# A change to a kernel

A Trainium2 kernel in raw Bass. Each change is traced through the code before it is run; then its result is given, and at the end why.

## The inputs

The reference program's inputs, by name, type and shape:

~~~text
L0_attn_a_x: float32 [16, 256, 128]
L0_attn_a_Wq: float32 [128, 128]
L0_attn_a_bq: float32 [128]
L0_attn_a_Wk: float32 [128, 128]
L0_attn_a_bk: float32 [128]
L0_attn_a_Wv: float32 [128, 128]
L0_attn_a_bv: float32 [128]
L0_attn_a_W1: float32 [128, 128]
L0_attn_a_b1: float32 [128]
L0_attn_a_W2: float32 [512, 128]
L0_attn_a_b2: float32 [512]
L0_attn_a_W3: float32 [128, 512]
L0_attn_a_b3: float32 [128]
L0_attn_b_Wq: float32 [128, 128]
L0_attn_b_bq: float32 [128]
L0_attn_b_Wk: float32 [2, 128, 128]
L0_attn_b_bk: float32 [2, 128]
L0_attn_b_Wv: float32 [2, 128, 128]
L0_attn_b_bv: float32 [2, 128]
L0_attn_b_Wo: float32 [128, 128]
L0_attn_b_bo: float32 [128]
L0_attn_b_ln_g: float32 [128]
L0_attn_b_ln_b: float32 [128]
L0_ffn_router_w: float32 [8, 128]
L0_ffn_w1: float32 [8, 512, 128]
L0_ffn_w2: float32 [8, 128, 512]
L1_attn_a_in_proj_w: float32 [512, 128]
L1_attn_a_conv_w: float32 [256, 1, 4]
L1_attn_a_x_proj_w: float32 [96, 256]
L1_attn_a_dt_proj_w: float32 [256, 64]
L1_attn_a_dt_proj_b: float32 [256]
L1_attn_a_A_log: float32 [256, 16]
L1_attn_a_D: float32 [256]
L1_attn_a_out_proj_w: float32 [128, 256]
L1_attn_b_W_qkv: float32 [128, 384]
L1_attn_b_W_proj: float32 [128, 128]
L1_attn_b_b_proj: float32 [128]
L1_attn_b_lambda_q1: float32 [4]
L1_attn_b_lambda_k1: float32 [4]
L1_attn_b_lambda_q2: float32 [4]
L1_attn_b_lambda_k2: float32 [4]
L1_attn_b_subln_w: float32 [8]
L1_ffn_Wg: float32 [128, 8]
L1_ffn_W1: float32 [8, 128, 256]
L1_ffn_W2: float32 [8, 256, 128]
L2_attn_a_W_in: float32 [512, 128]
L2_attn_a_W_x: float32 [34, 256]
L2_attn_a_W_dt: float32 [256, 1]
L2_attn_a_b_dt: float32 [256]
L2_attn_a_A_log: float32 [256, 16]
L2_attn_a_B_bias: float32 [16]
L2_attn_a_C_bias: float32 [16]
L2_attn_a_B_norm_w: float32 [16]
L2_attn_a_C_norm_w: float32 [16]
L2_attn_a_rope_freqs: float32 [8]
L2_attn_a_D: float32 [256]
L2_attn_a_W_out: float32 [128, 256]
L2_attn_b_W_Q: float32 [128, 1024]
L2_attn_b_W_K: float32 [128, 1024]
L2_attn_b_W_V: float32 [128, 1024]
L2_attn_b_gn_weight: float32 [128]
L2_attn_b_gn_bias: float32 [128]
L2_ffn_signatures_raw: float32 [64, 128]
L2_ffn_knot_values: float32 [8]
L2_ffn_temperature: float32 [1]
L2_ffn_compress_w1: float32 [128, 32]
L2_ffn_compress_b1: float32 [32]
L2_ffn_compress_w2: float32 [32, 2]
L2_ffn_compress_b2: float32 [2]
L2_ffn_spline_w1: float32 [64, 2, 16]
L2_ffn_spline_b1: float32 [64, 16]
L2_ffn_spline_w2: float32 [64, 16, 1]
L2_ffn_spline_b2: float32 [64, 1]
L2_ffn_directions: float32 [64, 128]
L2_ffn_norm_gamma: float32 [128]
L2_ffn_norm_beta: float32 [128]
L2_ffn_output_scale: float32 [1]
L3_attn_a_q_w: float32 [128, 128]
L3_attn_a_kv_w: float32 [16, 128]
L3_attn_a_proj_w: float32 [128, 128]
L3_attn_a_proj_b: float32 [128]
L3_attn_b_Wq: float32 [128, 128]
L3_attn_b_bq: float32 [128]
L3_attn_b_Wk: float32 [128, 128]
L3_attn_b_bk: float32 [128]
L3_attn_b_Wv: float32 [128, 128]
L3_attn_b_bv: float32 [128]
L3_attn_b_Wo: float32 [128, 128]
L3_attn_b_bo: float32 [128]
L3_attn_b_g1: float32 [128]
L3_attn_b_be1: float32 [128]
L3_attn_b_W1: float32 [128, 512]
L3_attn_b_b1: float32 [512]
L3_attn_b_W2: float32 [512, 128]
L3_attn_b_b2: float32 [128]
L3_attn_b_g2: float32 [128]
L3_attn_b_be2: float32 [128]
L3_ffn_router_w: float32 [8, 128]
L3_ffn_router_b: float32 [8]
L3_ffn_w1: float32 [8, 1024, 128]
L3_ffn_b1: float32 [8, 1024]
L3_ffn_w2: float32 [8, 128, 512]
L3_ffn_b2: float32 [8, 128]
~~~

## The kernel

This version passes the check below. Parts that the changes do not touch are left out, as marked.

~~~python
from contextlib import ExitStack
import numpy as np
import concourse.bass as bass
from concourse import mybir
F32 = mybir.dt.float32
BF16 = mybir.dt.bfloat16
U32 = mybir.dt.uint32
I32 = mybir.dt.int32
ALU = mybir.AluOpType
ACT = mybir.ActivationFunctionType
AX = mybir.AxisListType
P = 128
BATCH, SEQ, D = 16, 256, 128
TOKENS = BATCH * SEQ
TILES = TOKENS // P
GT = 4
GROUP = GT * P
GROUPS = TILES // GT
BPG = GROUP // SEQ
TPB = SEQ // P
LN_EPS = 1e-5
class Scope:
# ... lines 23 to 30 left out
    def sb(self, name, shape, dt=F32):
        return self.stack.enter_context(self.nc.sbuf_tensor(f"{self.name}_{name}", shape, dt))
    def ps(self, name, shape, dt=F32):
        return self.stack.enter_context(self.nc.psum_tensor(f"{self.name}_{name}", shape, dt))
    def two(self, name, shape):
        return [self.sb(f"{name}{m}", shape) for m in range(2)]
    def two_ps(self, name, shape):
        return [self.ps(f"{name}{m}", shape) for m in range(2)]
    def sem(self, name):
        self.sems.append(self.stack.enter_context(self.nc.semaphore(f"{self.name}_{name}")))
        return self.sems[-1]
    def clear(self):
        for sem in self.sems:
# ... lines 44 to 47 left out
class Core:
    def __init__(self, nc, dram):
        self.nc, self.dram = nc, dram
        self.stack = ExitStack()
        self.bufs = {}
        self.loads_started = 0
    def keep(self, name, shape, dt=F32):
        self.bufs[name] = self.stack.enter_context(self.nc.sbuf_tensor(name, shape, dt))
        return self.bufs[name]
def flat(ap):
    return ap.rearrange("p a n -> p (a n)")
def tile(buf, t):
    return flat(buf[:, bass.ds(t, 1), :])
def load_all(nc, k, weights):
    with Scope(nc, "load") as s:
        loaded, cleared = s.sem("loaded"), s.sem("cleared")
# ... lines 64 to 66 left out
        def _(sp):
            n = 0
            sp.dma_start(k.X[:], k.dram["x"]).then_inc(loaded, 16)
            for name in weights:
                sp.dma_start(k.bufs[name][:], k.dram[name]).then_inc(loaded, 16)
# ... lines 72 to 80 left out
        def _(dve):
            nc.vector.memset(k.PICK[:], 0.0).then_inc(cleared, 1)
            nc.vector.memset(k.ones[:], 1.0)
            nc.vector.memset(k.ones_row[:], 1.0)
def start_expert_load(nc, k, step):
    k.loads_started += 2
    layer = step[:2].upper()
    with Scope(nc, f"{step}_load{k.loads_started}") as s:
        block = s.block()
        @block.sync
        def _(sp):
            for buf, name in ((k.up, "w1"), (k.down, "w2")):
                src = k.dram[f"{layer}_ffn_{name}"]
                sp.dma_start(buf[:, 0:src.shape[1]], src).then_inc(k.weights_landed, 16)
# ... lines 95 to 112 left out
def layer_norm(nc, k, name, project=None, n_out=0, keep_rows=False, loads=(), keep_cols=True):
    with Scope(nc, name) as s:
# ... lines 115 to 121 left out
        turned = [s.ps(f"turned{i}", [P, GROUP]) for i in range(2)]
        proj = [s.ps(f"proj{i}", [P, 512]) for i in range(2)]
# ... lines 124 to 131 left out
        def _(sp):
            for buf, src, loaded in loads:
                sp.dma_start(buf, src).then_inc(loaded, 16)
        @block.vector
        def _(dve):
# ... lines 137 to 153 left out
            with dve.Fori(0, GROUPS // 2) as pair:
# ... lines 155 to 165 left out
        if keep_rows:
            @block.gpsimd
            def _(pool):
                pool.sem_inc(rows_kept, 2)
                with pool.Fori(0, GROUPS // 2) as pair:
# ... lines 171 to 174 left out
        def _(pe):
            pe.sem_inc(rows_free, 2)
            with pe.Fori(0, GROUPS // 2) as pair:
                g = pair * 2
                for i in range(2):
                    pe.wait_ge(rows_ready, g + (i + 1))
                    pe.wait_ge(turned_free, g + (i + 1))
                    for j in range(GT):
                        last = nc.tensor.transpose(turned[i][:, j * P:(j + 1) * P], rows[i][:, j, :], k.ident[:])
# ... lines 184 to 195 left out
        def _(act):
# ... lines 197 to 199 left out
            with act.Fori(0, GROUPS // 2) as pair:
                g = pair * 2
                for i in range(2):
                    act.wait_ge(turned_ready, g + (i + 1))
                    act.sem_inc(rows_free, 1)
                    xnt = k.XNT[:, bass.ds(g * GROUP + i * GROUP, GROUP)]
                    if project is not None:
                        copied = nc.scalar.copy(cols[i][:], turned[i][:])
                        copied.then_inc(cols_ready if keep_cols else turned_free, 1)
                    if keep_cols:
                        nc.scalar.copy(xnt, turned[i][:]).then_inc(turned_free, 1)
                if project is not None:
                    for i in range(2):
# ... lines 213 to 234 stand in the diff
        shifted = s.sb("shifted", [P, TILES, 8])
        e = s.sb("e", [P, TILES, 8])
        keep = k.KEEP
        top = s.sb("top", [P, TILES])
        total = s.sb("total", [P, TILES])
        shift_ready, exp_ready = s.sem("shift_ready"), s.sem("exp_ready")
        block = s.block()
        logits = k.LOG[:, :, 0:8]
        def per_tile(ap):
            return ap.rearrange("p (t a) -> p t a", a=1).to_broadcast([P, TILES, 8])
        @block.vector
        def _(dve):
            if bias is not None:
                nc.vector.tensor_tensor(logits, logits, bias[:].rearrange("p (a e) -> p a e", a=1)
# ... lines 249 to 257 stand in the diff
                nc.vector.tensor_tensor(e[:], e[:], keep[:], ALU.mult)
                dve.drain()
            nc.vector.tensor_reduce(total[:], e[:], AX.X, ALU.add)
            dve.drain()
            nc.vector.reciprocal(total[:], total[:])
            dve.drain()
# ... lines 264 to 270 stand in the diff
            act.wait_ge(shift_ready, 1)
            nc.scalar.activation(e[:], shifted[:], ACT.Exp).then_inc(exp_ready, 1)
def sparse_experts(nc, k, name, consts, choices, up_chunks, chunks, gated=False):
    HT = TILES // 2
    per_group = 10 if choices == 2 else 12
    NH = -(-(choices * HT + 7) // per_group) * per_group
    NT, NG = 2 * NH, 2 * NH // per_group
    UP = up_chunks * P
    before, carry, carry8, steps, tile_no = (consts[f"c_{n}"] for n in ("before", "carry16", "carry8", "steps", "tile_no"))
    with Scope(nc, name) as s:
        mask, incl, pos = s.sb("mask", [P, 2, 8, HT]), s.sb("incl", [P, 2, 8, HT]), s.sb("pos", [P, 2, 8, HT])
        reach, tiles, ends, base = s.sb("reach", [P, 16, HT]), s.sb("tiles", [P, 16]), s.sb("ends", [P, 16]), s.sb("base", [P, 16])
        high, low, total = s.sb("high", [P, TILES]), s.sb("low", [P, TILES]), s.sb("total", [P, TILES])
        slots = s.sb("slots", [P, 2, TILES], U32)
        own = s.sb("own", [P, 2, NH, 7])
        expert, expert_no = s.sb("expert", [P, NT]), s.sb("expert_no", [P, NT], U32)
        hit, gates = s.sb("hit", [P, 2, HT, 8]), s.sb("gates", [P, 2, TILES])
        grouped = lambda buf: buf.rearrange("p (j d) -> p j d", d=D)
        xin = [grouped(k.XNT[:, i * 12 * D:(i * 12 + per_group) * D]) for i in range(2)]
        yout = [grouped(flat(buf[:])[:, 0:per_group * D]) for buf in (k.LOG, k.PICK)]
# ... lines 291 to 295 left out
        if gated:
            biases = k.bufs["L3_ffn_b1"]
# ... lines 298 to 301 left out
        turned, down = s.two_ps("turned", [P, P]), s.two_ps("down", [P, D])
# ... lines 303 to 305 left out
        ranks = [s.ps(f"ranks{i}", [P, 256]) for i in range(2)] if not gated else [flat(up[i][:])[:, 0:256] for i in range(2)]
        ranks = [buf[:, 0:256] for buf in ranks]
# ... lines 308 to 313 left out
        turned_up, xt_ready, w1_ready, up_ready, shifted, silu_ready, hid_ready, down_ready, y_ready, added = (s.sem(n) for n in (
            "turned_up", "xt_ready", "w1_ready", "up_ready", "shifted", "silu_ready", "hid_ready", "down_ready", "y_ready", "added"))
# ... lines 316 to 332 left out
        def _(dve):
# ... lines 334 to 337 left out
            line = lambda buf: buf[:].rearrange("p h e t -> p (h e t)")
            nc.vector.tensor_tensor_scan(line(incl), carry[:], tile_ps, 0.0, ALU.mult, ALU.add)
            dve.drain()
            counts = incl[:].rearrange("p h e t -> p (h e) t")[:, :, HT - 1:HT].to_broadcast([P, 16, HT])
            nc.vector.tensor_tensor(reach[:], counts, steps[:].rearrange("p (a n) -> p a n", a=1).to_broadcast([P, 16, HT]), ALU.is_gt)
            nc.vector.tensor_tensor(line(pos), line(incl), tile_ps, ALU.subtract)
            dve.drain()
            nc.vector.tensor_reduce(tiles[:], reach[:], AX.X, ALU.add)
# ... lines 346 to 351 left out
            nc.vector.tensor_scalar(base[:], base[:], float(P), None, ALU.mult)
            dve.drain()
            by_expert = pos[:].rearrange("p h e t -> p (h e) t")
            nc.vector.tensor_tensor(by_expert, by_expert, base[:].rearrange("p (n a) -> p n a", a=1).to_broadcast([P, 16, HT]), ALU.add)
# ... lines 356 to 359 left out
            nc.vector.tensor_reduce(half_of(high[:]), by_token, AX.X, ALU.max)
            if choices == 2:
                nc.vector.tensor_reduce(half_of(total[:]), by_token, AX.X, ALU.add)
                dve.drain()
                nc.vector.tensor_tensor(low[:], total[:], high[:], ALU.subtract)
# ... lines 365 to 370 left out
            last_tile = ends[:].rearrange("p (h a e) -> p h a e", h=2, a=1)[:, :, :, 0:7].to_broadcast([P, 2, NH, 7])
            nc.vector.tensor_tensor(own[:], last_tile, tile_no[:, 0:NH].rearrange("p (h j e) -> p h j e", h=1, e=1).to_broadcast([P, 2, NH, 7]), ALU.is_le)
            dve.drain()
            nc.vector.tensor_reduce(expert[:].rearrange("p (h j) -> p h j", h=2), own[:], AX.X, ALU.add)
            dve.drain()
            nc.vector.tensor_copy(expert_no[:], expert[:]).then_inc(experts_ready, 1)
            gate = k.GATE[:].rearrange("p (h t) e -> p h t e", h=2)
            if choices == 2:
                for c, chosen in enumerate((low, high)):
                    nc.vector.tensor_tensor(hit[:], by_token, half_of(chosen[:]).rearrange("p h (t a) -> p h t a", a=1).to_broadcast([P, 2, HT, 8]), ALU.is_equal)
# ... lines 381 to 383 left out
                    nc.vector.tensor_reduce(half_of(gates[:, c, :]), hit[:], AX.X, ALU.add)
                    dve.drain()
            else:
                nc.vector.tensor_reduce(gates[:, 0, :], k.GATE[:], AX.X, ALU.add)
                dve.drain()
            def take_xt(j):
                dve.wait_ge(turned_up, j + 1)
                since(dve, up_ready, j - 2)
                nc.vector.tensor_copy(xt[j % 3][:], turned[j % 2][:]).then_inc(xt_ready, 1)
            def shift(j):
# ... lines 394 to 396 left out
                for n, (to, came) in enumerate(((shifted_b, up_b), (shifted_a, up))):
                    bias = biases[:, bass.ds(first + (1 - n) * chunks, chunks)].rearrange("p (c a) -> p c a", a=1).to_broadcast([P, chunks, P])
# ... lines 399 to 436 left out
        def _(act):
# ... lines 438 to 443 left out
            if gated:
                act.wait_ge(gates_up, 1)
                for h in range(2):
                    last = nc.scalar.copy(gates_t[:, h, :], turned[h][:])
# ... lines 448 to 467 left out
        def _(pool):
            if gated:
                nc.gpsimd.tensor_tensor(spread[:],
                                        k.bufs["L3_ffn_b2"][:].rearrange("p (a d) -> p a d", a=1).to_broadcast([P, HT, D]),
                                        k.bufs["c_own_tile"][:].rearrange("p (t a) -> p t a", a=1).to_broadcast([P, HT, D]),
# ... lines 473 to 488 left out
        def _(sp):
            def rows(bufs, g):
                h, g = divmod(g, NG // 2)
                return bufs[h][g * per_group * P:(g + 1) * per_group * P, :].rearrange("(j p) d -> p j d", p=P)
            def load(g):
                h = g // (NG // 2)
                sp.wait_ge(sent[h], 16 * (sent_start + choices * HT))
                since(sp, turned_up, (g - 1) * per_group)
# ... lines 497 to 505 left out
        def _(pe):
# ... lines 507 to 509 left out
            nc.tensor.matmul(ranks[1], k.ones[:], mask[:].rearrange("p h e t -> p (h e t)"), start=True, stop=True).then_inc(ranked, 1)
            if gated:
                for h in range(2):
                    last = nc.tensor.transpose(turned[h][:], k.GATE[:, h * HT:(h + 1) * HT, :].rearrange("p t e -> p (t e)"), k.ident[:])
# ... lines 514 to 524 left out
            def turn(j):
# ... lines 526 to 529 left out
                nc.tensor.transpose(turned[j % 2][:], xin[g % 2][:, i, :], k.ident[:]).then_inc(turned_up, 1)
# ... lines 531 to 558 left out
def sparse_consts(nc, k, s):
    landed = s.sem("consts_landed")
    shapes = [("c_before", [P, P]), ("c_carry16", [P, 256]), ("c_carry8", [P, 16]), ("c_steps", [P, 16]), ("c_tile_no", [P, 40])]
    bufs = {n: s.sb(n, shape) for n, shape in shapes}
    bufs["landed"], bufs["loads"] = landed, 16 * len(shapes)
    return bufs, [(bufs[n][:], k.dram[n], landed) for n, _ in shapes]
def l0_ffn(nc, k, name):
    with Scope(nc, name) as s:
        consts, loads = sparse_consts(nc, k, s)
        layer_norm(nc, k, name + "_ln", k.bufs["L0_ffn_router"], 8, keep_rows=True, loads=loads, keep_cols=False)
        softmax8(nc, k, name + "_gate", False)
        sparse_experts(nc, k, name + "_ffn", consts, 2, 4, 4)
def l3_ffn(nc, k, name):
    with Scope(nc, name) as s:
        consts, loads = sparse_consts(nc, k, s)
        layer_norm(nc, k, name + "_ln", k.bufs["L3_ffn_router"], 8, keep_rows=True, loads=loads, keep_cols=False)
        softmax8(nc, k, name + "_gate", True, k.bufs["L3_ffn_rb"])
# ... lines 576 to 595 stand in the diff
            return ap.rearrange("p (a t) -> p a t", a=1).to_broadcast([P, 8, TILES])
        def by_token(ap):
# ... lines 598 to 632 stand in the diff
            dve.drain()
            nc.vector.tensor_tensor(rank[:].rearrange("p e t -> p (e t)"), rank[:].rearrange("p e t -> p (e t)"), ties_tile[:], ALU.subtract)
            dve.drain()
            nc.vector.tensor_tensor(rank[:].rearrange("p e t -> p (e t)"), rank[:].rearrange("p e t -> p (e t)"), ties_before[:], ALU.add)
            dve.drain()
            nc.vector.tensor_tensor(cmp[:], rank[:], over_tiles(room[:]), ALU.is_lt)
            dve.drain()
            nc.vector.tensor_tensor(cmp[:], cmp[:], tie[:], ALU.mult)
            dve.drain()
            nc.vector.tensor_tensor(claim[:], claim[:], cmp[:], ALU.add)
            dve.drain()
            nc.vector.tensor_reduce(some[:], by_token(claim[:]), AX.X, ALU.max)
# ... lines 645 to 654 left out
            nc.vector.tensor_reduce(some[:], by_token(q[:]), AX.X, ALU.max)
            dve.drain()
            nc.vector.tensor_tensor(cmp[:], q[:], over_experts(some[:]), ALU.is_equal)
            dve.drain()
            nc.vector.tensor_tensor(cmp[:], cmp[:], weight[:], ALU.mult)
            dve.drain()
            nc.vector.tensor_reduce(some[:], by_token(cmp[:]), AX.X, ALU.max)
            dve.drain()
            nc.vector.tensor_tensor(cmp[:], cmp[:], over_experts(some[:]), ALU.is_equal)
            dve.drain()
            nc.vector.tensor_tensor(k.GATE[:], by_token(cmp[:]), by_token(p[:]), ALU.mult)
# ... lines 666 to 676 stand in the diff
            nc.tensor.matmul(ties_tile[:], k.ones[:], ties, start=True, stop=True).then_inc(ranked, 1)
def l1_ffn(nc, k, name):
    with Scope(nc, name) as s:
        consts, loads = sparse_consts(nc, k, s)
        layer_norm(nc, k, name + "_ln", k.bufs["L1_ffn_router"], 8, keep_rows=True, loads=loads, keep_cols=False)
        softmax8(nc, k, name + "_probs", None)
        claim_by_capacity(nc, k, name + "_claim")
        sparse_experts(nc, k, name + "_ffn", consts, 1, 2, 2)
# ... lines 685 to 691 left out
def per_row(ap, n):
    return ap.rearrange("p (m a) -> p m a", a=1).to_broadcast([P, ap.shape[1], n])
def l0_attn_a(nc, k, name):
    PAIRS = BATCH // 2
    with Scope(nc, name) as s:
# ... lines 697 to 699 left out
        loaded = s.sem("loaded")
        layer_norm(nc, k, name + "_ln", loads=[(w[n][:], k.dram[n], loaded) for n, _ in names])
# ... lines 702 to 706 left out
        proj, h2_ps = s.ps("proj", [P, TPB, 512]), s.ps("h2_ps", [P, 4, SEQ])
# ... lines 708 to 713 left out
        rooted, unit, turned, qk_ready = s.sem("rooted"), s.sem("unit"), s.sem("turned"), s.sem("qk_ready")
# ... lines 715 to 718 left out
        def over_phases(engine, step):
            step(0, None)
            with engine.Fori(0, PAIRS - 1) as pair:
# ... lines 722 to 727 left out
        def _(pe):
# ... lines 729 to 734 left out
            def turn(u, m):
                pe.wait_ge(unit, u + 1)
                for i in range(2):
                    for t in range(TPB):
                        last = nc.tensor.transpose(qkt_ps[m][:, i, t * P:(t + 1) * P], qkv[m][:, t, i * D:(i + 1) * D], k.ident[:])
                last.then_inc(turned, 1)
# ... lines 741 to 745 left out
            def mix(u, m):
                since(pe, mixed, u - m)
                pe.wait_ge(exped, u + 1)
                for kt in range(TPB):
                    nc.tensor.matmul(den_ps[m], k.ones[:], e[m][:, kt, :], start=(kt == 0), stop=(kt == TPB - 1))
# ... lines 751 to 801 left out
        def _(act):
# ... lines 803 to 807 left out
            def keep_qk(u, m):
                act.wait_ge(turned, u + 1)
# ... lines 810 to 844 left out
        def _(dve):
            def add_bias(u, m):
                dve.wait_ge(projected, u + 1)
                nc.vector.tensor_tensor(qkv[m][:], proj[:, :, 0:3 * D],
                                        w["L0a_bqkv"][:].rearrange("p (a n) -> p a n", a=1).to_broadcast([P, TPB, 3 * D]), ALU.add).then_inc(biased, 1)
# ... lines 850 to 852 left out
                nc.vector.tensor_reduce(norm[m][:], sq[m][:].rearrange("p t (i d) -> p (t i) d", d=D), AX.X, ALU.add).then_inc(squared, 1)
# ... lines 854 to 890 left out
def l0_attn_b(nc, k, name):
# ... lines 892 to 894 left out
    with Scope(nc, name) as s:
# ... lines 896 to 898 left out
        loaded = s.sem("loaded")
# ... lines 900 to 1026 left out
        def _(dve):
# ... lines 1028 to 1034 left out
            def square(u, m):
# ... lines 1036 to 1040 left out
                nc.vector.tensor_reduce(norm[m][:], sq[m][:].rearrange("p t (h d) -> p (t h) d", d=HD), AX.X, ALU.add).then_inc(squared, 1)
# ... lines 1042 to 1095 left out
def l3_attn_b(nc, k, name):
    HD, CH = 8, 4
    PAIRS = BATCH // 2
    with Scope(nc, name) as s:
# ... lines 1100 to 1104 left out
        loaded = s.sem("loaded")
# ... lines 1106 to 1276 left out
        def _(dve):
# ... lines 1278 to 1286 left out
            def square(u, m):
# ... lines 1288 to 1292 left out
                nc.vector.tensor_reduce(norm[m][:], sq[m][:].rearrange("p t (h d) -> p (t h) d", d=HD), AX.X, ALU.add).then_inc(squared, 1)
# ... lines 1294 to 1347 left out
def l3_attn_a(nc, k, name):
    H, HD, WIN = 16, 8, 32
# ... lines 1350 to 1352 left out
    with Scope(nc, name) as s:
# ... lines 1354 to 1356 left out
        loaded = s.sem("loaded")
# ... lines 1358 to 1361 left out
        p, top, den = s.two("p", [P, TPB * H, WIN]), s.sb("top", [P, TPB * H]), s.two("den", [P, TPB * H])
# ... lines 1363 to 1367 left out
        exped, turned, pt_ready, o_up, o_ready = s.sem("exped"), s.sem("turned"), s.sem("pt_ready"), s.sem("o_up"), s.sem("o_ready")
# ... lines 1369 to 1385 left out
        def _(pe):
            def turn_probs(u, m):
# ... lines 1388 to 1392 left out
                last.then_inc(turned, 1)
# ... lines 1394 to 1469 left out
        def _(act):
# ... lines 1471 to 1480 left out
            def step(i, par):
                if has(i):
                    act.wait_ge(turned, i + 1)
# ... lines 1484 to 1498 left out
        def _(dve):
# ... lines 1500 to 1505 left out
            def shift(u, m):
# ... lines 1507 to 1510 left out
                nc.vector.tensor_tensor(p[m][:], scores, per_row(top[:], WIN), ALU.subtract).then_inc(shifted, 1)
# ... lines 1512 to 1543 left out
ED, CHH, NST = 256, 2, 16
# ... lines 1545 to 1549 left out
        self.rest = s.sb("rest", [96, GROUP])
# ... lines 1551 to 1644 left out
def l1_attn_a(nc, k, name):
    R, TAPS = 64, 4
    with Scope(nc, name) as s:
# ... lines 1648 to 1651 left out
        loaded = s.sem("loaded")
# ... lines 1653 to 1739 left out
        def _(act):
# ... lines 1741 to 1748 left out
            def keep_bc(q):
                act.wait_ge(bc_up, q + 1)
                nc.scalar.copy(dt[:], aux[0:R, 0, :])
                nc.scalar.copy(scan.rest[0:2 * NST, :], aux[R:F, 0, :]).then_inc(bc_ready, 1)
# ... lines 1753 to 1843 left out
def l2_attn_a(nc, k, name):
# ... lines 1845 to 1851 left out
    with Scope(nc, name) as s:
# ... lines 1853 to 1857 left out
        loaded = s.sem("loaded")
# ... lines 1859 to 1867 left out
        ahead = s.sb("ahead", [P, CHH, BPG, SEQ])
# ... lines 1869 to 1876 left out
        delta_ready, sum_up, v_ready, turned = s.sem("delta_ready"), s.sem("sum_up"), s.sem("v_ready"), s.sem("turned")
# ... lines 1878 to 1882 left out
        def _(pe):
# ... lines 1884 to 1906 left out
            def sum_delta_turn(q, par):
# ... lines 1908 to 1912 left out
                nc.tensor.matmul(aux[0:BC, 1, :], w["c_quarter_turn"][:], v[:], start=True, stop=True).then_inc(turned, 1)
            def move_c(q):
                nc.tensor.matmul(aux[0:P - NST, 1, :], k.ident[0:BC, NST:P], bc, start=True, stop=True).then_inc(c_up, 1)
            def sum_cb(q):
                pe.wait_ge(cb_ready, q + 1)
                nc.tensor.matmul(aux[:, 1, :], k.ones[0:NST, :], cb, start=True, stop=True).then_inc(cb_up, 1)
# ... lines 1919 to 1963 left out
        def _(pool):
            nc.gpsimd.memset(ahead[:, :, :, SEQ - 1:SEQ], 0.0).then_inc(cleared, 1)
# ... lines 1966 to 2024 left out
        def _(dve):
# ... lines 2026 to 2075 left out
            def turn_bc(q, par):
                dve.wait_ge(turned, q + 1)
# ... lines 2078 to 2083 left out
            def multiply_cb(q):
                dve.wait_ge(c_up, q + 1)
                nc.vector.tensor_tensor(cb, scan.rest[0:NST, :], aux[0:NST, 1, :], ALU.mult).then_inc(cb_ready, 1)
# ... lines 2087 to 2159 left out
        loaded = s.sem("loaded")
# ... lines 2161 to 2304 left out
def l2_ffn(nc, k, name):
    NT, NC, KN = 64, 8, 8
    NS = NC + NT
    with Scope(nc, name + "_sig") as s:
        raw, q, low = s.sb("raw", [P, NT]), s.sb("q", [P, NT]), s.sb("low", [P, NT])
        loaded = s.sem("loaded")
        block = s.block()
        @block.sync
        def _(sp):
            sp.dma_start(raw[:], k.dram["L2f_sig"]).then_inc(loaded, 16)
# ... lines 2315 to 2333 left out
    with Scope(nc, name + "_pick") as s:
# ... lines 2335 to 2340 left out
        top, own, off = s.sb("top", [P, TILES]), s.sb("own", [P, TILES, NC]), s.sb("off", [P, TILES, NC])
        q = s.sb("q", [P, TILES, NT])
        loaded, temp_ready, over_ready, used = s.sem("loaded"), s.sem("temp_ready"), s.sem("over_ready"), s.sem("used")
        block = s.block()
        @block.sync
        def _(sp):
            for n, _ in names:
                sp.dma_start(w[n][:], k.dram[n]).then_inc(loaded, 16)
# ... lines 2349 to 2408 left out
    BPG = 1
    with Scope(nc, name + "_mix") as s:
# ... lines 2411 to 2419 left out
        sp, mag = s.two("sp", [P, PT, 2, G2]), s.two("mag", [P, PT])
# ... lines 2421 to 2427 left out
        loaded, picked_ready, turned, pt_ready = s.sem("loaded"), s.sem("picked_ready"), s.sem("turned"), s.sem("pt_ready")
# ... lines 2429 to 2432 left out
        def _(sp):
            for n, _ in names:
                sp.dma_start(w[n][:], k.dram[n]).then_inc(loaded, 16)
        @block.tensor
        def _(pe):
            pe.wait_ge(loaded, 16 * len(names))
            pe.wait_ge(table_ready, 1)
            with pe.Fori(0, BATCH // RING) as turn:
                for pair in ((0, 1), (2, 3)):
                    for m in pair:
# ... lines 2443 to 2445 left out
                        nc.tensor.matmul(hid_ps[m][:, 0:SEQ], w["L2f_cw1"][:], k.XNT[:, bass.ds(u * SEQ, SEQ)], start=True, stop=True).then_inc(turned, 1)
# ... lines 2447 to 2461 left out
        def _(act):
            act.wait_ge(loaded, 16 * len(names))
            act.sem_inc(rows_used, 2)
            with act.Fori(0, BATCH // RING) as turn:
                for pair in ((0, 1), (2, 3)):
# ... lines 2467 to 2470 left out
                    for m in pair:
                        u = turn * RING + m
                        act.wait_ge(turned, u + 1)
# ... lines 2474 to 2497 left out
        def _(dve):
            def over_tiles(ap):
                return ap[:].rearrange("p (a n) -> p a n", a=1).to_broadcast([P, PT, D])
            def mix(turn, half):
# ... lines 2502 to 2508 left out
                total = a[:, :, 0, :]
# ... lines 2510 to 2553 left out
def l1_attn_b(nc, k, name):
# ... lines 2555 to 2561 left out
    with Scope(nc, name) as s:
# ... lines 2563 to 2565 left out
        loaded = s.sem("loaded")
# ... lines 2567 to 2575 left out
        rest = [flat(buf[:]) for buf in e[H - 2:]]
        top = [s.sb(f"top{i}", [P, TPB, 2, H // 2]) for i in range(2)]
# ... lines 2578 to 2595 left out
        o_up, mixed_ready, turned, num_ready = s.sem("o_up"), s.sem("mixed_ready"), s.sem("turned"), s.sem("num_ready")
# ... lines 2597 to 2615 left out
        def _(sp):
# ... lines 2617 to 2626 left out
            def load(u):
                b, i = divmod(u, 2)
                for rows, buf in zip(stacked, (qr[u % RING], kr[u % RING])):
                    for par in range(2):
                        src = rows[:, i * H + par:(i + 1) * H:2, b * SEQ:(b + 1) * SEQ]
                        sp.dma_start(buf[par * 64:par * 64 + ROWS, :, :], src).then_inc(landed[u % RING], 16)
# ... lines 2633 to 2639 left out
            for buf in kr:
                for r in (FIRST_TOP, 64 + FIRST_TOP):
                    for i in range(2):
                        sp.dma_start(buf[r:r + 3, i * 4:i * 4 + 4, :], e[i][0:3, :, :].bitcast(BF16)).then_inc(ones_in, 16)
# ... lines 2644 to 2663 left out
        def _(pe):
# ... lines 2665 to 2713 left out
            def turn_mixed(turn, n, c):
# ... lines 2715 to 2717 left out
                last.then_inc(turned, 1)
# ... lines 2719 to 2803 left out
        def _(act):
# ... lines 2805 to 2818 left out
            def keep_num(turn, n, c):
                act.wait_ge(turned, (turn * RING + n) * NG + (c + 1))
# ... lines 2821 to 2863 left out
        def _(pool):
            nc.gpsimd.memset(minus[:], -0.5)
            for c in range(len(PREP)):
# ... lines 2867 to 2869 left out
                nc.gpsimd.tensor_tensor(lo[c], rest[c % 2], mid[c], ALU.subtract).then_inc(lo_ready, 1)
# ... lines 2871 to 2894 left out
            def norm_heads(b):
# ... lines 2896 to 2901 left out
                nc.gpsimd.tensor_tensor(by_tile, by_tile, sub[:].rearrange("p (a n) -> p a n", a=1).to_broadcast([P, TPB, D]), ALU.mult).then_inc(o_ready, 1)
# ... lines 2903 to 2923 left out
        def _(dve):
            for buf in (*qr, *kr):
                for r in (32, 96):
                    nc.vector.memset(buf[r:r + 32, :, :], 0.0)
            nc.vector.memset(e[0][0:3, :, :].bitcast(BF16), 1.0)
            nc.vector.memset(e[1][0:3, :, :].bitcast(BF16), 1.0).then_inc(ones_ready, 1)
            for buf in vx:
                nc.vector.memset(buf[:], 0.0)
# ... lines 2932 to 2934 left out
            nc.vector.tensor_scalar(sub[:].rearrange("p (h d) -> p h d", h=H),
                                    w["L1b_sub"][:].rearrange("p (a d) -> p a d", a=1).to_broadcast([P, H, VD]),
                                    1.0 - LAMBDA_INIT, None, ALU.mult)
            dve.drain()
            for buf in vx:
                nc.vector.memset(buf[:, :, :, VD:VD + 1], 1.0)
            nc.vector.tensor_reduce(lam[:], prod[:], AX.X, ALU.add).then_inc(consts_ready, 1)
# ... lines 2942 to 2945 left out
            for c in range(len(PREP)):
                dve.wait_ge(hi_ready, c + 1)
                since(dve, lo_ready, c - 1)
                nc.vector.tensor_tensor(rest[c % 2], flat(m_ps[c % 3][:]), hi[c], ALU.subtract).then_inc(rest_ready, 1)
            def keep_max(turn, n, h):
                dve.wait_ge(m_up, (turn * RING + n) * H + (h + 1))
                nc.vector.tensor_reduce(top[n % 2][:, :, h % 2, h // 2], m_ps[BANK[n * H + h]][:], AX.X, ALU.max).then_inc(max_ready, 1)
# ... lines 2953 to 2955 left out
            def mean_square(b):
                dve.wait_ge(sq_ready, b + 1)
                nc.vector.tensor_reduce(ms[:], sq, AX.X, ALU.add)
# ... lines 2959 to 2989 left out
def layouts(inp):
    a = {n: np.asarray(v) for n, v in inp.items()}
    o = {"x": a["L0_attn_a_x"].reshape(TILES, P, D).transpose(1, 0, 2), "c_ident": np.eye(P, dtype=np.float32)}
    o["L0_ffn_router"] = a["L0_ffn_router_w"].T
# ... lines 2994 to 3001 left out
    o["c_own_tile"] = np.repeat(np.eye(P // 8, dtype=np.float32), 8, axis=0)
# ... lines 3003 to 3005 left out
    o["c_before"] = np.triu(np.ones((P, P), np.float32), 1)
    o["c_not_first_tile"] = np.broadcast_to((np.arange(8 * TILES) % TILES > 0).astype(np.float32), (P, 8 * TILES))
    o["c_carry16"] = np.broadcast_to((np.arange(256) % 16 > 0).astype(np.float32), (P, 256))
    o["c_carry8"] = np.broadcast_to((np.arange(16) % 8 > 0).astype(np.float32), (P, 16))
    o["c_steps"] = np.broadcast_to(P * np.arange(16, dtype=np.float32), (P, 16))
    o["c_tile_no"] = np.broadcast_to(np.arange(40, dtype=np.float32), (P, 40))
    o["c_early_first"] = np.broadcast_to(np.repeat(8 - np.arange(8, dtype=np.float32), TILES), (P, 8 * TILES))
# ... lines 3013 to 3034 left out
    o["c_head_of_row8"] = np.repeat(np.eye(16, dtype=np.float32), 8, axis=0)
    o["c_blocks32x8"] = np.kron(np.eye(4, dtype=np.float32), np.ones((32, 8), np.float32))
    o["c_pick"] = np.tile(np.eye(32, dtype=np.float32), (3, 1))
# ... lines 3038 to 3044 left out
    wx = np.zeros((65, 256), np.float32)
# ... lines 3046 to 3052 left out
    o["c_mean16"] = np.tile(np.kron(np.eye(2, dtype=np.float32), np.ones((16, 16), np.float32) / 16), (1, 4))
    quarter = np.kron(np.array([[0, 1], [-1, 0]], np.float32), np.eye(8, dtype=np.float32))
    o["c_quarter_turn"] = np.kron(np.eye(2, dtype=np.float32), quarter)
    o["c_not_first"] = np.broadcast_to((np.arange(GROUP) % SEQ > 0).astype(np.float32), (32, GROUP))
# ... lines 3057 to 3063 left out
    inv_freq = 1.0 / 10000.0 ** (np.arange(0, 64, 2, dtype=np.float32) / 64)
    ang = np.repeat(np.arange(SEQ, dtype=np.float32)[:, None] * inv_freq[None, :], 2, axis=-1).astype(np.float32).T
    sign = np.where(np.arange(64) % 2 == 0, -1, 1).astype(np.float32)[:, None]
    o["c_cos"], o["c_sin"] = np.tile(np.cos(ang), (1, BPG)), np.tile(np.sin(ang) * sign, (1, BPG))
    diff = np.arange(SEQ)[:, None] - np.arange(SEQ)[None, :]
    decay = np.where(diff >= 0, np.float32(0.96875) ** np.maximum(diff, 0).astype(np.float32), 0).astype(np.float32)
    o["c_decay"] = np.concatenate([decay[0:P, 0:P], decay[P:, :]], axis=1)
    o["L2f_sig"] = a["L2_ffn_signatures_raw"].T
    o["L2f_temp"], o["L2f_knots"] = spread(a["L2_ffn_temperature"]), spread(a["L2_ffn_knot_values"])
    o["L2f_scale"] = spread(a["L2_ffn_output_scale"])
    o["L2f_cw1"], o["L2f_cb1"] = a["L2_ffn_compress_w1"], a["L2_ffn_compress_b1"].reshape(32, 1)
    o["L2f_cw2"], o["L2f_cb2"] = a["L2_ffn_compress_w2"], np.tile(a["L2_ffn_compress_b2"], TPB).reshape(1, 2 * TPB)
    table = np.concatenate([a["L2_ffn_spline_w1"].reshape(64, 32), a["L2_ffn_spline_b1"], a["L2_ffn_spline_w2"].reshape(64, 16),
                            a["L2_ffn_spline_b2"], a["L2_ffn_directions"]], axis=1)
# ... lines 3078 to 3083 stand in the diff
    o["L1b_wo"], o["L1b_bo"] = a["L1_attn_b_W_proj"], np.tile(a["L1_attn_b_b_proj"], TPB).reshape(1, TPB * D)
    o["L1b_lam"] = spread(np.concatenate([a["L1_attn_b_lambda_" + n] for n in ("q1", "q2", "k1", "k2")]))
# ... lines 3086 to 3092 stand in the diff
STEPS = {f.__name__: f for f in (l0_ffn, l3_ffn, l1_ffn, l0_attn_a, l0_attn_b,
                                l3_attn_a, l3_attn_b, l1_attn_a, l2_attn_a,
                                l1_attn_b, l2_attn_b, l2_ffn)}
PLAN = ["l0_attn_a",
        "l0_ffn",
        "l0_attn_b",
        "l0_ffn",
        "l1_attn_a",
        "l1_ffn",
# ... lines 3102 to 3111 left out
def build(nc, dram, out, plan):
    k = Core(nc, dram)
    with k.stack:
        k.X = k.keep("X", [P, TILES, D])
        k.XN = k.keep("XN", [P, TILES, D])
        k.XNT = k.keep("XNT", [P, TOKENS])
        k.LOG = k.keep("LOG", [P, TILES, 72])
        k.PICK = k.keep("PICK", [P, TILES, 64])
        k.SIG = k.keep("SIG", [P, 72])
        k.ones = k.keep("ones", [P, P])
        k.ones_row = k.keep("ones_row", [1, GROUP])
        k.GATE = k.keep("GATE", [P, TILES, 8])
        k.stats = flat(k.LOG[:])[:, 64 * TILES:70 * TILES].rearrange("p (t s) -> p t s", s=6)
        k.stats_taken = False
        k.KEEP = flat(k.PICK[:])[:, 56 * TILES:].rearrange("p (t e) -> p t e", e=8)
        k.ident = k.keep("c_ident", [P, P])
        k.up = k.keep("up", [P, max(dram[f"L{i}_ffn_w1"].shape[1] for i in (0, 1, 3))])
        k.down = k.keep("down", [P, max(dram[f"L{i}_ffn_w2"].shape[1] for i in (0, 1, 3))])
# ... lines 3130 to 3135 left out
        for name, needed_by in RESIDENT:
            if any(p.startswith(needed_by) for p in plan):
                k.keep(name, list(dram[name].shape))
                weights.append(name)
        load_all(nc, k, weights)
        experts = [p for p in plan if p in ("l0_ffn", "l1_ffn", "l3_ffn")]
# ... lines 3142 to 3154 left out
def kernel(**inputs):
# ... lines 3156 to 3159 left out
    dram = {n: nc.dram_tensor(f"in_{n}", a.shape, mybir.dt.from_np(a.dtype), kind="ExternalInput").ap()
            for n, a in arrays.items()}
    out = nc.dram_tensor("out_x", (BATCH, SEQ, D), F32, kind="ExternalOutput").ap()
    build(nc, dram, out.rearrange("b (t p) d -> p (b t) d", p=P), PLAN)
    r = run_bass_kernel_spmd(nc, [{f"in_{n}": a for n, a in arrays.items()}], core_ids=[0])
    return r.results[0]["out_x"]
~~~

## The check

Each version is built for the chip and then run in the instruction-level simulator with its race detector on. The run must end, and the outputs must be finite and agree with the reference within bounds. A version can fail by a data race, a semaphore race, a deadlock, NaN or inf, wrong values, a read of memory that it has not written, or a refusal by the build. The simulator fills memory that was never written with NaN and refuses most reads of bytes that still belong to an earlier tile. The race detector takes semaphore waits and drains, with what follows from them, as order. Queue order serves between TensorE's matmuls and transposes, except in the row-tile case below; on another engine it does not order a compute instruction's write after an earlier compute instruction's read, whatever the distance. It also counts as data races, when nothing orders them, two engines on one PSUM bank and 32-partition quadrant, reads included; two matmuls from different row tiles of one tiling mode into one bank and quadrant; and two Pool instructions in which different Q7 cores both read or both write the same 16 partitions, the cores being counted from each operand's start partition. A wait on an engine's compute instruction covers its earlier compute instructions. Most reads of SBUF or PSUM bytes last written under another tensor's name are refused, padding included.

## Change 1, to the kernel above

~~~diff
--- before.py
+++ after.py
@@ -213,22 +213,30 @@
                         act.wait_ge(proj_ready, g + (i + 1))
                         nc.scalar.copy(k.LOG[:, bass.ds(g * GT + i * GT, GT), 0:n_out],
                                        proj[i][:, 0:GT * n_out].rearrange("p (t n) -> p t n", n=n_out)).then_inc(logits_kept, 1)
-def rank_below_two(nc, dve, s, probs, keep):
-    ahead = s.sb("ahead", [P, TILES, 8])
-    cmp = s.sb("cmp", [P, TILES, 8])
-    nc.vector.memset(ahead[:], 0.0)
-    for j in range(8):
-        pj = probs[:, :, j:j + 1]
+def keep_best_two(nc, dve, s, values, best, early, keep):
+    mark = s.sb("mark", [P, TILES, 8])
+    rest = s.sb("rest", [P, TILES, 8])
+    second = s.sb("second", [P, TILES])
+    lead = s.sb("lead", [P, TILES])
+    weight = early[:].rearrange("p (a e) -> p a e", a=1).to_broadcast([P, TILES, 8])
+    def per_tile(buf):
+        return buf[:].rearrange("p (t a) -> p t a", a=1).to_broadcast([P, TILES, 8])
+    def first_equal(held, top, out):
+        nc.vector.tensor_tensor(mark[:], held, per_tile(top), ALU.is_equal)
         dve.drain()
-        if j > 0:
-            nc.vector.tensor_tensor(cmp[:, :, 0:j], pj.to_broadcast([P, TILES, j]), probs[:, :, 0:j], ALU.is_gt)
-        if j < 7:
-            nc.vector.tensor_tensor(cmp[:, :, j + 1:8], pj.to_broadcast([P, TILES, 7 - j]), probs[:, :, j + 1:8], ALU.is_ge)
-        nc.vector.memset(cmp[:, :, j:j + 1], 0.0)
+        nc.vector.tensor_tensor(mark[:], mark[:], weight, ALU.mult)
         dve.drain()
-        nc.vector.tensor_tensor(ahead[:], ahead[:], cmp[:], ALU.add)
+        nc.vector.tensor_reduce(lead[:], mark[:], AX.X, ALU.max)
+        dve.drain()
+        nc.vector.tensor_tensor(out[:], mark[:], per_tile(lead), ALU.is_equal)
+        dve.drain()
+    first_equal(values, best, keep)
+    nc.vector.scalar_tensor_tensor(out=rest[:], in0=keep[:], scalar=-3.0e38, in1=values, op0=ALU.mult, op1=ALU.add)
     dve.drain()
-    nc.vector.tensor_scalar(keep[:], ahead[:], 2.0, None, ALU.is_lt)
+    nc.vector.tensor_reduce(second[:], rest[:], AX.X, ALU.max)
+    dve.drain()
+    first_equal(rest[:], second, mark)
+    nc.vector.tensor_tensor(keep[:], keep[:], mark[:], ALU.add)
     dve.drain()
 def softmax8(nc, k, name, top2_first, bias=None):
     with Scope(nc, name) as s:
@@ -249,9 +257,9 @@
                                         .to_broadcast([P, TILES, 8]), ALU.add)
                 dve.drain()
             nc.vector.tensor_reduce(top[:], logits, AX.X, ALU.max)
+            dve.drain()
             if top2_first:
-                rank_below_two(nc, dve, s, k.LOG[:, :, 0:8], keep)
-            dve.drain()
+                keep_best_two(nc, dve, s, logits, top, k.bufs["c_early"], keep)
             nc.vector.tensor_tensor(shifted[:], logits, per_tile(top[:]), ALU.subtract).then_inc(shift_ready, 1)
             dve.wait_ge(exp_ready, 1)
             if top2_first:
@@ -264,7 +272,9 @@
             nc.vector.tensor_tensor(k.GATE[:], e[:], per_tile(total[:]), ALU.mult)
             if top2_first is False:
                 dve.drain()
-                rank_below_two(nc, dve, s, k.GATE, keep)
+                nc.vector.tensor_reduce(top[:], k.GATE[:], AX.X, ALU.max)
+                dve.drain()
+                keep_best_two(nc, dve, s, k.GATE[:], top, k.bufs["c_early"], keep)
                 nc.vector.tensor_tensor(k.GATE[:], k.GATE[:], keep[:], ALU.mult)
         @block.scalar
         def _(act):
@@ -576,20 +586,23 @@
         sparse_experts(nc, k, name + "_ffn", consts, 2, 8, 4, gated=True)
 def claim_by_capacity(nc, k, name):
     cap = TOKENS // 8
+    BITS = 30
     with Scope(nc, name) as s:
         before, carry, weight = s.sb("before", [P, P]), s.sb("carry", [P, 8 * TILES]), s.sb("weight", [P, 8, TILES])
         p = s.sb("p", [P, 8, TILES])
-        floor, cand, bits = s.sb("floor", [P, 8], U32), s.sb("cand", [P, 3, 8], U32), s.sb("bits", [P, 3, 8], U32)
-        take, reach, counts = s.sb("take", [P, 3, 8], U32), s.sb("reach", [P, 3, 8, TILES]), s.sb("counts", [P, 3, 8])
+        floor, cand, bits = s.sb("floor", [P, 8], U32), s.sb("cand", [P, 4], U32), s.sb("bits", [P, BITS // 2, 4], U32)
+        best, taken, counts, reach = s.sb("best", [P, 1]), s.sb("taken", [P, 4]), s.sb("counts", [P, 4]), s.sb("reach", [P, 3, 256])
+        turned, same, lines = s.sb("turned", [P, 256]), s.sb("same", [P, P]), s.sb("lines", [8, P])
         cmp, tie = s.sb("cmp", [P, 8, TILES]), s.sb("tie", [P, 8, TILES])
         rank, claim, q = s.sb("rank", [P, 8, TILES]), s.sb("claim", [P, 8, TILES]), s.sb("q", [P, 8, TILES])
         some, count, room = s.sb("some", [P, TILES]), s.sb("count", [P, 8]), s.sb("room", [P, 8])
-        totals, total = s.ps("totals", [P, 3, 8]), s.ps("total", [P, 8])
+        totals, total = s.ps("totals", [P, 4]), s.ps("total", [P, 8])
+        turned_ps, floors_ps = s.ps("turned_ps", [P, 256]), s.ps("floors_ps", [P, 8])
         ties_before, ties_tile = s.ps("ties_before", [P, 8 * TILES]), s.ps("ties_tile", [P, 8 * TILES])
         loaded, counted, totalled = s.sem("loaded"), s.sem("counted"), s.sem("totalled")
         tied, ranked = s.sem("tied"), s.sem("ranked")
+        turned_up, lined, floored = (s.sem(n) for n in ("turned_up", "lined", "floored"))
         block = s.block()
-        BITS = 30
         def over_tiles(ap):
             return ap.rearrange("p (e a) -> p e a", a=1).to_broadcast([P, 8, TILES])
         def over_experts(ap):
@@ -598,35 +611,41 @@
             return ap.rearrange("p e t -> p t e")
         @block.sync
         def _(sp):
+            sp.dma_start(same[:], k.dram["c_same_expert"]).then_inc(loaded, 16)
             sp.dma_start(before[:], k.dram["c_before"]).then_inc(loaded, 16)
             sp.dma_start(carry[:], k.dram["c_not_first_tile"]).then_inc(loaded, 16)
             sp.dma_start(weight[:].rearrange("p e t -> p (e t)"), k.dram["c_early_first"]).then_inc(loaded, 16)
         @block.vector
         def _(dve):
+            for n in range(BITS // 2):
+                for j in range(4):
+                    nc.vector.memset(bits[:, n, j:j + 1], j << (BITS - 2 * n - 2))
+            nc.vector.memset(counts[:], float(P))
+            nc.vector.memset(best[:], 0.0)
+            dve.wait_ge(turned_up, 1)
+            nc.vector.tensor_copy(turned[:], turned_ps[:])
+            dve.drain()
+            for n in range(BITS // 2):
+                nc.vector.tensor_tensor(cand[:], best[:].bitcast(U32).to_broadcast([P, 4]), bits[:, n, :], ALU.bitwise_or)
+                dve.drain()
+                for j in range(1, 4):
+                    last = nc.vector.tensor_scalar(reach[:, j - 1, :], turned[:], cand[:, j:j + 1].bitcast(F32), None, ALU.is_ge, ALU.add, accum_out=counts[:, j:j + 1])
+                last.then_inc(counted, 1)
+                dve.wait_ge(totalled, n + 1)
+                nc.vector.scalar_tensor_tensor(out=taken[:], in0=totals[:], scalar=float(cap), in1=cand[:].bitcast(F32), op0=ALU.is_ge, op1=ALU.min)
+                dve.drain()
+                nc.vector.tensor_reduce(best[:], taken[:], AX.X, ALU.max)
+                dve.drain()
+            nc.vector.tensor_copy(lines[:], best[0:8, 0:1].to_broadcast([8, P])).then_inc(lined, 1)
             nc.vector.tensor_copy(by_token(p[:]), k.GATE[:])
-            nc.vector.memset(floor[:], 0)
-            for j in range(3):
-                nc.vector.memset(bits[:, j, :], (j + 1) << (BITS - 2))
-            dve.drain()
-            p3 = p[:].rearrange("p (a e) t -> p a e t", a=1).to_broadcast([P, 3, 8, TILES])
-            with dve.Fori(0, BITS // 2) as b:
-                nc.vector.tensor_tensor(cand[:], floor[:].rearrange("p (a e) -> p a e", a=1).to_broadcast([P, 3, 8]), bits[:], ALU.bitwise_or)
-                dve.drain()
-                nc.vector.tensor_tensor(reach[:], p3, cand[:].bitcast(F32).rearrange("p j (e a) -> p j e a", a=1).to_broadcast([P, 3, 8, TILES]), ALU.is_ge)
-                nc.vector.tensor_scalar(bits[:], bits[:], 2, None, ALU.logical_shift_right)
-                dve.drain()
-                nc.vector.tensor_reduce(counts[:], reach[:], AX.X, ALU.add).then_inc(counted, 1)
-                dve.wait_ge(totalled, b + 1)
-                nc.vector.tensor_scalar(take[:], totals[:], float(cap), None, ALU.is_ge)
-                dve.drain()
-                for j in range(3):
-                    nc.vector.copy_predicated(floor[:], take[:, j, :], cand[:, j, :])
-                    dve.drain()
+            dve.wait_ge(floored, 1)
+            nc.vector.tensor_copy(floor[:].bitcast(F32), floors_ps[:])
+            dve.drain()
             nc.vector.tensor_tensor(claim[:], p[:], over_tiles(floor[:].bitcast(F32)), ALU.is_gt)
             nc.vector.tensor_tensor(tie[:], p[:], over_tiles(floor[:].bitcast(F32)), ALU.is_equal)
             dve.drain()
             nc.vector.tensor_reduce(count[:], claim[:], AX.X, ALU.add).then_inc(tied, 1)
-            dve.wait_ge(loaded, 48)
+            dve.wait_ge(loaded, 64)
             dve.wait_ge(ranked, 1)
             nc.vector.tensor_scalar(room[:], total[:], -1.0, float(cap), ALU.mult, ALU.add)
             nc.vector.tensor_tensor_scan(rank[:].rearrange("p e t -> p (e t)"), carry[:], ties_tile[:], 0.0, ALU.mult, ALU.add)
@@ -666,11 +685,16 @@
             nc.vector.tensor_copy(k.KEEP[:], by_token(cmp[:]))
         @block.tensor
         def _(pe):
-            with pe.Fori(0, BITS // 2) as b:
-                pe.wait_ge(counted, b + 1)
-                nc.tensor.matmul(totals[:], k.ones[:], counts[:], start=True, stop=True).then_inc(totalled, 1)
+            for h in range(2):
+                last = nc.tensor.transpose(turned_ps[:, h * P:(h + 1) * P], k.GATE[:, h * 16:(h + 1) * 16, :].rearrange("p t e -> p (t e)"), k.ident[:])
+            last.then_inc(turned_up, 1)
+            pe.wait_ge(loaded, 64)
+            for n in range(BITS // 2):
+                pe.wait_ge(counted, n + 1)
+                nc.tensor.matmul(totals[:], same[:], counts[:], start=True, stop=True).then_inc(totalled, 1)
+            pe.wait_ge(lined, 1)
+            nc.tensor.transpose(floors_ps[:], lines[:], k.ident[0:8, 0:8]).then_inc(floored, 1)
             pe.wait_ge(tied, 1)
-            pe.wait_ge(loaded, 48)
             ties = tie[:].rearrange("p e t -> p (e t)")
             nc.tensor.matmul(total[:], k.ones[:], count[:], start=True, stop=True)
             nc.tensor.matmul(ties_before[:], before[:], ties, start=True, stop=True)
@@ -3078,6 +3102,8 @@
     o["L2f_table"] = np.tile(table, (2, 1))
     o["L2f_gamma"], o["L2f_beta"] = spread(a["L2_ffn_norm_gamma"]), spread(a["L2_ffn_norm_beta"])
     o["c_first8"] = spread(8 - np.arange(8, dtype=np.float32))
+    o["c_early"] = o["c_first8"]
+    o["c_same_expert"] = np.kron(np.ones((16, 16), np.float32), np.eye(8, dtype=np.float32))
     o["c_first64"] = spread(64 - np.arange(64, dtype=np.float32))
     o["c_minus_knot"] = spread(-np.arange(8, dtype=np.float32))
     o["L1b_wqk"], o["L1b_wv"] = a["L1_attn_b_W_qkv"][:, 0:2 * D], a["L1_attn_b_W_qkv"][:, 2 * D:]
@@ -3086,7 +3112,7 @@
     o["L1b_sub"] = spread(a["L1_attn_b_subln_w"])
     o["c_heads8"] = np.kron(np.eye(16, dtype=np.float32), np.ones((8, 8), np.float32))
     return o
-RESIDENT = [("L0_ffn_router", "l0_ffn"),
+RESIDENT = [("c_early", "l"), ("L0_ffn_router", "l0_ffn"),
             ("L1_ffn_router", "l1_ffn"),
             ("L3_ffn_router", "l3_ffn"), ("L3_ffn_rb", "l3_ffn"), ("L3_ffn_b1", "l3_ffn"),
             ("L3_ffn_b2", "l3_ffn"), ("c_own_tile", "l3_ffn")]
~~~

### Trace

1. The diff in order.
 - `rank_below_two` becomes `keep_best_two`, with SBUF `mark`, `rest` (1024 bytes each per partition), `second` and `lead` (128 each).
 - `softmax8`: the drain moves ahead of the branch. The `False` path recomputes `top` from `k.GATE`.
 - `claim_by_capacity` allocations: new `cand` [P,4], `bits` [P,15,4], `best`, `taken`, `counts` [P,4], `reach` [P,3,256], `turned`, `same`, `lines`. PSUM now holds `totals`, `total`, `turned_ps`, `floors_ps`, `ties_before` and `ties_tile`. Three semaphores are added.
 - DVE: a transposed search unrolled 15 times, then `lines`, and `floor` from PSUM. `loaded` is awaited at 64.
 - PE: two transposes, 15 matmuls with `same`, and a transpose of `lines`.
 - Constants `c_early` (resident) and `c_same_expert`.

2. `keep_best_two`, ordering. The chain is `mark` = is_equal, drain, `mark` times weight, drain, `lead` = max, drain, `out` = is_equal, drain. Then `rest`, drain, `second`, drain. The second call rewrites `mark`, last read by the equality that wrote `keep`; a drain follows that read. `lead` is rewritten after drains too. In the second call `out` is `mark`, an in-place elementwise operation of the same shape, drained before `keep + mark`. No write after read is left open.

3. `keep_best_two`, values. Take a row with maxima at experts 2 and 5. The weights are 8-e, so `mark` holds 6 and 3, `lead` is 6 and only expert 2 is kept. `rest` at expert 2 is -3.0e38 plus its value, finite in fp32; expert 5 then has the `second` value. The old code counted an earlier equal value as ahead (`is_ge` towards later experts, `is_gt` towards earlier ones), so tie handling matches. Unmatched entries are 0, and `lead` is at least 1, so they never match.

4. Is `c_early` written before use? `RESIDENT` holds `("c_early", "l")`, and every plan name starts with "l". It is kept with its dram shape and appended to `weights`, which `load_all` loads by DMA under the buffer's own name. The dram dict comes from all arrays and `layouts` sets the key. The wait inside `load_all` is left out; the router weights take the same loop, and the count there cannot be checked.

5. `softmax8`, `False` path. `top` is rewritten from `k.GATE`. Its earlier reader is the `shifted` subtraction that increments `shift_ready`; ScalarE waits on that and DVE waits on `exp_ready`, so the read has ended. The `k.GATE` write is drained first, and the reduce is drained before `keep_best_two`. The later in-place `k.GATE` multiply follows the function's closing drain.

6. PSUM space. Six tensors, each under 2 KiB. Could several share a bank? With byte packing, the old `totals` (96), `total` (32), `ties_before` (1024) and `ties_tile` (1024) would put `ties_tile` at 1152 to 2176, across a bank, and one matmul output must stay in one bank by the Trainium skill's page "PSUM — Partial Sum Buffer". The passing version therefore points to one bank each. Six of eight are used. SBUF growth is about 2 KB for this scope: `turned` 1024, `same` 512, `lines` 512, `bits` 240, small ones less what was removed.

7. Transposes in. For h=0, `k.GATE[:, 0:16, :]` flattens to [128,128] with column t*8+e, so `turned_ps` row r holds expert r%8 for tokens of tile r//8. For h=1, columns 128..255 take tiles 16..31. Is `k.GATE` finished? It was written by DVE in the preceding scope without an increment. This leans on a block's end to carry that order. At the end of this block DVE overwrites `k.GATE`; it has waited on `turned_up`, which covers both PE reads.

8. Search values. `bits` at n=0 is j<<28, at n=7 j<<14, at n=14 j<<0: 30 bits, each with a two-bit mantissa and exact as a memset value. Column 0 of `counts` stays 128, and `same` sums 16 rows of one expert, giving 2048 against cap 512, so the current floor always qualifies. Columns 1 to 3 hold at most 256 each, with totals at most 4096. `same[k,m]` is 1 where k%8 equals m%8, so row m receives expert m%8.

9. Does `min` with a comparison result damage a candidate? `taken` is min(1 or 0, cand). At n=2 the largest candidate is 0x3f000000, 0.5. At n=3 j=2 may give 1.0 and j=3 gives 1.5; nothing in a softmax reaches 1.5, so its count is 0 and `taken` 0. A candidate of 1.0 gives min(1,1)=1. From n=0 a nonzero candidate is at least 0x10000000, a normal number, and `best` becomes normal with typical probabilities. The max picks the largest qualifying candidate, as the old ordered predicated copies did.

10. The accumulating `tensor_scalar`. `is_ge` against a [P,1] fp32 pointer, `None`, then `ALU.add` with `accum_out`. The skill's PSUM page mentions `tensor_scalar` with an accumulator output but does not say how the second op is taken. Reading it as the reduction gives the count the code wants. The outputs are fp32 to separate columns and separate `reach` rows, so the three do not overlap.

11. Search ordering. n=0: memsets and `turned`, drain; `cand`, drain; three counts, the last increments `counted` to 1; PE waits 1 and raises `totalled` to 1; DVE waits 1, `taken`, drain, `best`, drain. n=1 rewrites `cand`, read by `taken` before a drain, and `counts`, read by a PE matmul already awaited. PE's second write to `totals` waits for `counted` 2, issued after the drained DVE read. n=14 uses 15 and 15. `scalar_tensor_tensor` has one PSUM input, the other in SBUF.

12. Out of the search. `best[0:8]` broadcasts to `lines` [8,128] after a drain. PE waits `lined`; with `ident[0:8, 0:8]` the output is [128,8], row p holding all eight floors. Its K=8 row tile lands in `floors_ps` alone, so no other row tile meets it there. DVE waits `floored`, copies to `floor` under its own name, drains, then compares; that drain also covers the `p` copy.

13. Loads. Four DMAs give 64; PE waits 64 before the first use of `same`, and `before` is covered by the same wait. DVE waits 64 before `carry` and `weight`. No partial count is used, and neither engine waits on the other in a circle: PE's first transposes need nothing from this block.

14. Weighing. No ordering fault or value fault emerged. The riskiest access is `counts`, written through `accum_out` and rewritten each round; `dve.wait_ge(totalled, n + 1)` closes it. The remaining doubt is builder acceptance and meaning of the accumulating form. The forecast is a pass.

Verdict before the run: it passes the check (chance of passing: 85 in 100).

### Result

The version passed the check. It also gave the right result on a Trainium2 chip.

## Why change 1 passed

A near version failed with a data race:

~~~text
RaceCondition: Single-core race (core 0)
WRITE(s5_l1_ffn_claim_reach) without proper synchronization with prior op WRITE(s5_l1_ffn_claim_reach) which is DVE instruction #1870, but this WRITE is only synchronized with DVE instructions through #1869.
[cut]
~~~

From that version to this one:

~~~diff
--- before.py
+++ after.py
@@ -592,5 +592,5 @@
         p = s.sb("p", [P, 8, TILES])
         floor, cand, bits = s.sb("floor", [P, 8], U32), s.sb("cand", [P, 4], U32), s.sb("bits", [P, BITS // 2, 4], U32)
-        best, taken, counts, reach = s.sb("best", [P, 1]), s.sb("taken", [P, 4]), s.sb("counts", [P, 4]), s.sb("reach", [P, 256])
+        best, taken, counts, reach = s.sb("best", [P, 1]), s.sb("taken", [P, 4]), s.sb("counts", [P, 4]), s.sb("reach", [P, 3, 256])
         turned, same, lines = s.sb("turned", [P, 256]), s.sb("same", [P, P]), s.sb("lines", [8, P])
         cmp, tie = s.sb("cmp", [P, 8, TILES]), s.sb("tie", [P, 8, TILES])
@@ -630,8 +630,8 @@
                 dve.drain()
                 for j in range(1, 4):
-                    last = nc.vector.tensor_scalar(reach[:], turned[:], cand[:, j:j + 1].bitcast(F32), None, ALU.is_ge, ALU.add, accum_out=counts[:, j:j + 1])
+                    last = nc.vector.tensor_scalar(reach[:, j - 1, :], turned[:], cand[:, j:j + 1].bitcast(F32), None, ALU.is_ge, ALU.add, accum_out=counts[:, j:j + 1])
                 last.then_inc(counted, 1)
                 dve.wait_ge(totalled, n + 1)
-                nc.vector.scalar_tensor_tensor(out=taken[:], in0=totals[:], scalar=float(cap), in1=cand[:].bitcast(F32), op0=ALU.is_ge, op1=ALU.mult)
+                nc.vector.scalar_tensor_tensor(out=taken[:], in0=totals[:], scalar=float(cap), in1=cand[:].bitcast(F32), op0=ALU.is_ge, op1=ALU.min)
                 dve.drain()
                 nc.vector.tensor_reduce(best[:], taken[:], AX.X, ALU.max)
~~~

The place where it could most easily have broken is the three counting instructions of each search round. They run back to back on DVE with no drain between them, and each writes a full 256-value comparison result that no later line reads. This version gives each one its own row, `reach[:, j - 1, :]` of `reach` [P, 3, 256], and its own column, `counts[:, j:j + 1]`, so no two of the three write the same bytes. The next round rewrites the rows only after `dve.wait_ge(totalled, n + 1)` and several drains.

The near version wrote `reach[:]` of a [P, 256] buffer three times. Its message names two DVE writes of `reach`, the earlier being #1870, with order reaching only #1869. Likely these are j = 1 and j = 2 of a round. The deciding rule comes from the message: issue order on DVE does not order a write after a write to the same bytes. The other differing line, `ALU.mult` to `ALU.min`, touches no `reach` bytes and plays no part in this message. `counts` itself is kept from PE's read by the `totalled` wait.

The trace in hindsight. The forecast was right. Step 10 decided it: `reach` rows and `counts` columns do not overlap; step 11 ordered the rounds. Step 14 named `counts` the riskiest access, while the near version broke on `reach`.

One false step, 9: "From n=0 a nonzero candidate is at least 0x10000000". That is certain at n=0 only; if `best` is still 0, j=1 at n=1 gives 0x04000000, and at n=14 gives 1. Harmless in this run.

Step 4 leans on left-out lines of `load_all`, step 7 on the order that a block's end gives, which the printed code does not show, and step 6 infers one bank per PSUM tensor. Step 10 guessed the meaning of `ALU.add` with `accum_out`; the build, the pass and the right chip result settle that doubt for these inputs.

To carry over. When a change adds an unrolled loop of undrained VectorE instructions with `accum_out`, check the main output as well as the accumulator for repeated bytes, even where nothing reads it.
